# A change to a kernel

A Trainium2 kernel in Tile for eight cores. Each change is traced through the code before it is run; then its result is given, and at the end why.

## The inputs

From the reference program:

~~~python
kernel_name = 'mk_recurrent_d1_jaxref_r8_c19768'
_drawn_inputs = setup_float32
def setup_float32(seed: int=0):
    np.random.seed(seed)
    _w = jnp.asarray
    def _L0_attn_setup():
        import jax, jax.numpy as jnp
        import numpy as np
        B, S, E, H = (2, 256, 256, 16)
        NOPE, ROPE, VD = (128, 64, 128)
        QH = NOPE + ROPE
        LORA = 64
        ROPE_THETA = 10000.0
        EPS = 1e-06
        def _rope(xp, cos, sin):
            d2 = xp.shape[-1] // 2
            x1, x2 = (xp[..., :d2], xp[..., d2:])
            return jnp.concatenate([x1 * cos - x2 * sin, x2 * cos + x1 * sin], axis=-1)
        key = jax.random.key(0)
        ks = jax.random.split(key, 5)
        sd = lambda n: 1.0 / np.sqrt(n)
        return {'x': jax.random.normal(ks[0], (B, S, E), jnp.float32), 'wq': jax.random.normal(ks[1], (E, H * QH), jnp.float32) * sd(E), 'wkv_a': jax.random.normal(ks[2], (E, LORA + ROPE), jnp.float32) * sd(E), 'wkv_b': jax.random.normal(ks[3], (LORA, H * (NOPE + VD)), jnp.float32) * sd(LORA), 'wo': jax.random.normal(ks[4], (H * VD, E), jnp.float32) * sd(H * VD), 'kv_norm_scale': jnp.ones((LORA,), jnp.float32)}
    _L0_attn_in = _L0_attn_setup()
    def _L0_ffn_setup():
        import jax, jax.numpy as jnp
        import numpy as np
        HIDDEN = 256
        INTER = 704
        B, S = (2, 256)
        def _ternary(key, shape):
            return jax.random.randint(key, shape, -1, 2).astype(jnp.float32)
        key = jax.random.key(0)
        ks = jax.random.split(key, 7)
        x = jax.random.normal(ks[0], (B, S, HIDDEN), dtype=jnp.float32)
        gate_w = _ternary(ks[1], (INTER, HIDDEN))
        up_w = _ternary(ks[2], (INTER, HIDDEN))
        down_w = _ternary(ks[3], (HIDDEN, INTER))
        gate_s = jax.random.uniform(ks[4], (INTER,), minval=0.01, maxval=0.1, dtype=jnp.float32)
        up_s = jax.random.uniform(ks[5], (INTER,), minval=0.01, maxval=0.1, dtype=jnp.float32)
        down_s = jax.random.uniform(ks[6], (HIDDEN,), minval=0.01, maxval=0.1, dtype=jnp.float32)
        return {'x': x, 'gate_w': gate_w, 'up_w': up_w, 'down_w': down_w, 'gate_s': gate_s, 'up_s': up_s, 'down_s': down_s}
    _L0_ffn_in = _L0_ffn_setup()
    _d = {'L0_attn_x': _L0_attn_in['x'], 'L0_attn_wq': _L0_attn_in['wq'], 'L0_attn_wkv_a': _L0_attn_in['wkv_a'], 'L0_attn_wkv_b': _L0_attn_in['wkv_b'], 'L0_attn_wo': _L0_attn_in['wo'], 'L0_attn_kv_norm_scale': _L0_attn_in['kv_norm_scale'], 'L0_ffn_gate_w': _L0_ffn_in['gate_w'], 'L0_ffn_up_w': _L0_ffn_in['up_w'], 'L0_ffn_down_w': _L0_ffn_in['down_w'], 'L0_ffn_gate_s': _L0_ffn_in['gate_s'], 'L0_ffn_up_s': _L0_ffn_in['up_s'], 'L0_ffn_down_s': _L0_ffn_in['down_s']}
    _x0 = _d['L0_attn_x']
    _d['L0_attn_x'] = jax.random.normal(jax.random.fold_in(jax.random.key(0), 1), (1, 2048, 256), dtype=_x0.dtype)
    del _x0
    return _d
def setup_float32(seed=0):
    import zlib
    import numpy as np
    out = dict(_drawn_inputs(seed))
    spreads = {'L0_attn_kv_norm_scale': (1.0, 0.6)}
    factors = {'L0_ffn_up_s': 2.809}
    for name, (base, spread) in spreads.items():
        noise = np.random.default_rng([zlib.crc32(name.encode()), seed]).standard_normal(out[name].shape)
        drawn = base * np.exp(spread * noise) if base else spread * noise
        out[name] = jnp.asarray(drawn.astype(out[name].dtype))
    for name, factor in factors.items():
        out[name] = (out[name] * factor).astype(out[name].dtype)
    return out
def setup_inputs():
    return {k: jnp.asarray(v).astype(jnp.bfloat16) for k, v in setup_float32(0).items()}
~~~

## The kernel

This version passes the check below.

~~~python
import contextlib
import numpy as np
import ml_dtypes
import concourse.bass as bass
from concourse import mybir
AF = mybir.ActivationFunctionType
ALU = mybir.AluOpType
BF = mybir.dt.bfloat16
F32 = mybir.dt.float32
NC = 8
S, E, H, NOPE, ROPE, VD, LORA = 2048, 256, 16, 128, 64, 128, 64
INTER = 704
NQ = S // NC
ISL = INTER // NC
SCALE = float((NOPE + ROPE) ** -0.5)
L_LO, L_HI = 1e-30, 1e20
CHUNKS = ((6,), (5,), (4, 7), (2, 3), (0, 1))
def input_shard_spec():
    ax = ("core_a", "core_b", "hbm")
    return {
        "L0_attn_wq": (None, ax),
        "L0_attn_wkv_b": (None, ax),
        "L0_attn_wo": (ax, None),
        "L0_ffn_gate_w": (ax, None),
        "L0_ffn_up_w": (ax, None),
        "L0_ffn_down_w": (ax, None),
        "L0_ffn_gate_s": (ax,),
        "L0_ffn_up_s": (ax,),
        "L0_ffn_down_s": (ax,),
    }
def _tables():
    pos = np.arange(S, dtype=np.float64)
    inv = 1.0 / 10000.0 ** (np.arange(0, ROPE, 2, dtype=np.float64) / ROPE)
    ang = pos[:, None] * inv
    cos, sin = np.cos(ang), np.sin(ang)
    c64 = np.concatenate([cos, cos], 1)
    s64 = np.concatenate([-sin, sin], 1)
    q = np.zeros((NC, 128, 2, NQ), np.float32)
    k = np.zeros((NC, 128, 2, 2, 64), np.float32)
    mask = np.zeros((NC, 128, 256), np.float32)
    for r in range(NC):
        p = 8 * np.arange(NQ) + r
        for hh in range(2):
            q[r, hh * 64:(hh + 1) * 64, 0] = c64[p].T
            q[r, hh * 64:(hh + 1) * 64, 1] = s64[p].T
        own = slice(r * NQ, (r + 1) * NQ)
        k[r, :, 0] = c64[own].reshape(2, 128, 64).transpose(1, 0, 2)
        k[r, :, 1] = s64[own].reshape(2, 128, 64).transpose(1, 0, 2)
        m = np.arange(128)[:, None] <= (8 * np.arange(16)[None, :] + r)
        mask[r] = np.tile(m.reshape(128, 1, 16), (1, 16, 1)).reshape(128, 256)
    q = q.reshape(NC, 128, 2, 8, 32)[:, :, :, [b for ch in CHUNKS for b in ch]]
    q = np.concatenate([q[:, :, :, :1].reshape(NC, 128, 64), q[:, :, :, 1:].reshape(NC, 128, 448)], 2)
    return q.astype(np.float16), k.reshape(NC, 128, 256).astype(np.float16), mask
def kernel(tc, ins, outs):
    nc = tc.nc
    x, wkva, wq = ins["L0_attn_x"], ins["L0_attn_wkv_a"], ins["L0_attn_wq"]
    wkvb, wo, kns = ins["L0_attn_wkv_b"], ins["L0_attn_wo"], ins["L0_attn_kv_norm_scale"]
    out = outs[0]
    qt_np, kt_np, mask_np = _tables()
    qtab_d = nc.inline_tensor(qt_np, name="rope_q")
    ktab_d = nc.inline_tensor(kt_np, name="rope_k")
    mask_d = nc.inline_tensor(mask_np.astype(ml_dtypes.bfloat16), name="cmask")
    with contextlib.ExitStack() as st:
        sb = st.enter_context(tc.sbuf_pool(name="sb", bufs=1))
        wk = st.enter_context(tc.sbuf_pool(name="wk", bufs=4))
        ps = st.enter_context(tc.psum_pool(name="ps", bufs=2))
        def T(shape, dt, name):
            return sb.tile(shape, dt, name=name)
        pe_all = T([128, NC, 2, 128], BF, "pe_all")
        abs_all = T([128, NC, 2, 128], BF, "abs_all")
        KT = T([128, NC, 256], BF, "KT")
        V = T([128, NC, 2, 66], BF, "V")
        w3_all = T([128, NC, 800], BF, "w3_all")
        y1_all = T([128, NC, E], BF, "y1_all")
        y0_all = T([128, NC, E], BF, "y0_all")
        y1b_all = T([128, NC, E], BF, "y1b_all")
        y2_all = T([128, NC, 2, E], BF, "y2_all")
        ok_all = T([1, NC, 16], BF, "ok_all")
        pe_m = T([128, 2, 128], BF, "pe_m")
        abs_m = T([128, 2, 128], BF, "abs_m")
        klT = T([128, 256], BF, "klT")
        vm = T([128, 2, 66], BF, "vm")
        w3_m = T([128, 800], BF, "w3_m")
        y1 = T([128, E], BF, "y1")
        y0 = T([128, E], BF, "y0")
        y1b = T([128, E], BF, "y1b")
        y2 = T([128, 2, E], BF, "y2")
        ok_m = T([1, 16], BF, "ok_m")
        cc = st.enter_context(tc.collective(
            replica_groups=[list(range(NC))], sems=11,
            shared_outs=[t[:] for t in (pe_all, abs_all, KT, V, w3_all, y1_all, y0_all, y1b_all, y2_all, ok_all)]))
        def bcast(i, dst, src, pat):
            inc = cc.remote_dma_broadcast_einops(dst, src, remote_sem=cc.sems[i], repeat=pat)
            cc.wait_inc(cc.sems[i], inc, acquire=[dst])
        nc.scalar.preload_act_table_set("exp_and_others")
        pid = nc.sync.partition_id()
        xk = T([128, 2, E], BF, "xk")
        xs = T([128, 2, E], BF, "xs")
        wqs = T([128, 2, 384], BF, "wqs")
        was = T([128, 2, 128], BF, "was")
        ident = T([128, 128], BF, "ident_s")
        wkv_s = T([64, 512], BF, "wkv_s")
        kns_s = T([128, 1], BF, "kns_s")
        ktab = T([128, 2, 2, 64], mybir.dt.float16, "ktab")
        qtA = T([128, 2, 32], mybir.dt.float16, "qtA")
        qtB = T([128, 2, 224], mybir.dt.float16, "qtB")
        def qtab(a, ch):
            o = sum(32 * len(c) for c in CHUNKS[1:CHUNKS.index(ch)])
            t = qtA[:, a, :] if ch == CHUNKS[0] else qtB[:, a, o:o + 32 * len(ch)]
            return t.unsqueeze(1).to_broadcast([128, 8, 32 * len(ch)])
        def segs(ch):
            if ch[-1] - ch[0] == len(ch) - 1:
                return [(0, 32 * len(ch), 2 * ch[0])]
            return [(32 * k, 32, 2 * b) for k, b in enumerate(ch)]
        mask = T([128, 256], BF, "mask")
        wo_s = T([128, 2, E], BF, "wo_s")
        gu_s = T([ISL, 2, E], BF, "gu_s")
        dn_s = T([32, INTER], BF, "dn_s")
        gus = T([ISL, 2], BF, "gus")
        dns = T([32, 1], BF, "dns")
        xv = x[0].rearrange("(t p r) e -> p t r e", p=128, r=NC)
        warm = T([128, 128], BF, "warm")
        cO = T([128, 128], BF, "cO")
        cD = T([128, 128], BF, "cD")
        mhalf = T([128, 2], F32, "mhalf")
        wac = T([128, 2, 192], BF, "wac")
        xT = T([128, 2, 2, 128], BF, "xT")
        xk2 = xk[:].rearrange("p t (c e) -> p t e c", e=2)
        stats = T([128, 4, 6], F32, "stats")
        mv = T([128, 4, 2], F32, "mv")
        ww = T([128, 2], F32, "ww")
        vp = T([128, 6], F32, "vp")
        rs = T([128, 6], F32, "rs")
        ss = T([128, 2], F32, "ss")
        knv = T([128, 1], F32, "knv")
        knk = T([128, 1], F32, "knk")
        swp = T([128, 4, 32], BF, "swp")
        wqT = T([128, 2, E], BF, "wqT")
        wkvT = T([128, 2, 2, 64], BF, "wkvT")
        kl = T([128, 2, 128], BF, "kl")
        sq = T([128, 2, 64], F32, "sq")
        ka = T([128, 2, 64], F32, "ka")
        kb = T([128, 2, 64], F32, "kb")
        xn = T([128, 2, E], BF, "xn")
        xnT = T([128, 2, NQ], BF, "xnT")
        st.enter_context(tc.manual_schedule())
        nc.scalar.dma_start(out=was[:], in_=wkva.rearrange("(p t) c -> p t c", t=2))
        nc.scalar.dma_start(out=wqs[:], in_=wq.rearrange("(t p) c -> p t c", p=128))
        nc.scalar.dma_start(out=wkv_s[:], in_=wkvb[:, :])
        nc.sync.dma_start(out=xk[:], in_=x[0].rearrange("(r t p) e -> p r t e", p=128, t=2)[:, bass.ds(pid, 1)].rearrange("p r t e -> p (r t) e"))
        nc.sync.dma_start(out=xs[:], in_=xv[:, :, bass.ds(pid, 1), :].rearrange("p t r e -> p t (r e)"))
        nc.sync.dma_start(out=ktab[:].rearrange("p a t c -> p (a t c)"), in_=ktab_d[bass.ds(pid, 1), :, :].rearrange("r p c -> p (r c)"))
        nc.sync.dma_start(out=qtA[:].rearrange("p a c -> p (a c)"), in_=qtab_d[bass.ds(pid, 1), :, 0:64].rearrange("r p c -> p (r c)"))
        nc.vector.memset(warm[:], 0.0)
        nc.gpsimd.memset(ident[:], 0.0)
        nc.gpsimd.affine_select(out=ident[:], in_=ident[:], compare_op=ALU.not_equal, fill=1.0, base=0, pattern=[[-1, 128]], channel_multiplier=1)
        nc.gpsimd.memset(cO[:], -1.0 / E)
        for h in range(2):
            nc.gpsimd.dma_start(out=kns_s[h * 64:h * 64 + 64], in_=kns[:].unsqueeze(1))
        nc.gpsimd.memset(mhalf[:], -0.5)
        nc.gpsimd.memset(vm[:, :, 64:66], 1.0)
        nc.gpsimd.memset(w3_m[64:128, 512:544], 0.0)
        nc.gpsimd.memset(knk[:], 1.0)
        nc.vector.tensor_scalar(out=cD[:], in0=ident[:], scalar1=-1.0 / E, scalar2=None, op0=ALU.add)
        for b in range(4):
            nc.vector.tensor_copy(out=swp[:, b, :], in_=ident[:, 32 * (b ^ 1):32 * (b ^ 1) + 32])
        pwm = ps.tile([128, 4, 128], F32, name="pwm", tag="sc")
        def dummies(n, dst=None):
            for _ in range(n):
                nc.tensor.matmul(out=(pwm[:, 0, :] if dst is None else dst[:]), lhsT=warm[:], rhs=warm[:], start=True, stop=True)
        dummies(18)
        pwa = ps.tile([128, 2, 192], F32, name="pwa", tag="m")
        for e in range(2):
            for o0, i0, n in ((0, 0, 128), (128, 96, 32), (160, 64, 32)):
                for f in range(2):
                    nc.tensor.matmul(out=pwa[:, e, o0:o0 + n], lhsT=(cD if e == f else cO)[:], rhs=was[:, f, i0:i0 + n], start=(f == 0), stop=(f == 1))
        nc.scalar.activation(out=wac[:], in_=pwa[:], func=AF.Copy)
        nc.vector.tensor_copy(out=pe_m[:].rearrange("p t (h c) -> p t h c", h=2),
                              in_=wqs[:].rearrange("p t (h c) -> p t h c", h=2)[:, :, :, 128:192])
        bcast(0, pe_all[:], pe_m[:], "R p t c -> S p R t c")
        nc.gpsimd.tensor_copy(out=knv[:], in_=kns_s[:])
        nc.gpsimd.tensor_copy(out=knk[0:64], in_=kns_s[0:64])
        pq = ps.tile([128, 2, E], BF, name="pq", tag="m")
        for h in range(2):
            for e in range(2):
                nc.tensor.transpose(out=pq[:, h, e * 128:(e + 1) * 128], in_=wqs[:, e, h * 192:h * 192 + 128], identity=ident[:])
        nc.scalar.activation(out=wqT[:], in_=pq[:], func=AF.Copy)
        pw = ps.tile([128, 2, 2, 64], BF, name="pw", tag="sc")
        for h in range(2):
            for c in range(2):
                nc.tensor.transpose(out=pw[:, c, h, :], in_=wkv_s[:, (h * 2 + c) * 128:(h * 2 + c + 1) * 128], identity=ident[0:64, 0:64])
        pxT = []
        for t in range(2):
            p = ps.tile([128, 2, 128], BF, name="pxT", tag="acc")
            for e in range(2):
                nc.tensor.transpose(out=p[:, e, :], in_=xk2[:, t, e, :], identity=ident[:])
            pxT.append(p)
        nc.scalar.activation(out=xT[:, 0], in_=pxT[0][:], func=AF.Copy)
        nc.vector.bn_stats(out=stats[:, 0, :], in_=xk[:, 0, :])
        nc.vector.tensor_copy(out=wkvT[:], in_=pw[:])
        nc.vector.bn_stats(out=stats[:, 3, :], in_=xs[:, 1, :])
        nc.vector.bn_aggr(out=mv[:, 0, :], in_=stats[:, 0, :])
        nc.vector.bn_aggr(out=mv[:, 1, :], in_=stats[:, 3, :])
        nc.vector.tensor_scalar(out=vp[:, 0:2], in0=mv[:, 0:2, 1], scalar1=1e-5, scalar2=None, op0=ALU.add)
        nc.gpsimd.tensor_tensor(out=rs[:, 0:2], in0=vp[:, 0:2], in1=mhalf[:], op=ALU.pow)
        nc.vector.bn_stats(out=stats[:, 1, :], in_=xk[:, 1, :])
        nc.vector.tensor_scalar(out=ww[:, 0:1], in0=vp[:, 0:1], scalar1=1e-6, scalar2=None, op0=ALU.mult)
        nc.vector.bn_aggr(out=mv[:, 2, :], in_=stats[:, 1, :])
        nc.vector.tensor_scalar(out=vp[:, 3:4], in0=mv[:, 2, 1:2], scalar1=1e-5, scalar2=None, op0=ALU.add)
        pab = ps.tile([128, 2, 2, 64], F32, name="pab", tag="m")
        for e in range(2):
            for h in range(2):
                nc.tensor.matmul(out=pab[:, e, h, :], lhsT=wqT[:, h, e * 128:(e + 1) * 128], rhs=wkvT[:, 0, h, :], start=True, stop=True)
        nc.scalar.activation(out=abs_m[:].rearrange("p e (h l) -> p e h l", h=2), in_=pab[:], func=AF.Copy)
        nc.scalar.activation(out=xT[:, 1], in_=pxT[1][:], func=AF.Copy)
        bcast(1, abs_all[:], abs_m[:], "R p t c -> S p R t c")
        dummies(1)
        pk = []
        for t in range(2):
            p = ps.tile([128, 192], F32, name="pk", tag="acc")
            dummies(5 * t)
            for e in range(2):
                nc.tensor.matmul(out=p[:], lhsT=xT[:, t, e, :], rhs=wac[:, e, :], start=(e == 0), stop=(e == 1))
            pk.append(p)
            nc.scalar.activation(out=sq[:, t, :], in_=p[:, 0:64], func=AF.Square, accum_out=ss[:, t:t + 1])
        def k_rope(t, c, a):
            nc.vector.scalar_tensor_tensor(out=(ka, kb)[a][:, t], in0=pk[t][:, 64 + a * 64:128 + a * 64], scalar=rs[:, c:c + 1], in1=ktab[:, a, t], op0=ALU.mult, op1=ALU.mult)
        def k_add(t):
            nc.vector.tensor_tensor(out=kl[:, t, 64:128], in0=ka[:, t], in1=kb[:, t], op=ALU.add)
        def k_out(t):
            p = ps.tile([128, 128], BF, name="pkT", tag="m")
            nc.tensor.transpose(out=p[:], in_=kl[:, t, :], identity=ident[:])
            if t == 0:
                nc.vector.tensor_scalar(out=klT[:, 0:128], in0=p[:], scalar1=knk[:, 0:1], scalar2=None, op0=ALU.mult)
            else:
                nc.scalar.activation(out=klT[:, 128:256], in_=p[:], func=AF.Copy, scale=knk[:, 0:1])
            bcast((2, 10)[t], KT[:, :, t * 128:(t + 1) * 128], klT[:, t * 128:(t + 1) * 128], "R p c -> S p R c")
        nc.vector.tensor_scalar(out=vp[:, 2:3], in0=ss[:, 0:1], scalar1=1.0 / LORA, scalar2=ww[:, 0:1], op0=ALU.mult, op1=ALU.add)
        nc.gpsimd.tensor_tensor(out=rs[:, 2:3], in0=vp[:, 2:3], in1=mhalf[:, 0:1], op=ALU.pow)
        nc.vector.tensor_scalar(out=ww[:, 1:2], in0=vp[:, 3:4], scalar1=1e-6, scalar2=None, op0=ALU.mult)
        nc.vector.memset(qtB[0:1, 0, 0:1], 0.0)
        nc.sync.dma_start(out=qtB[:].rearrange("p a c -> p (a c)"), in_=qtab_d[bass.ds(pid, 1), :, 64:512].rearrange("r p c -> p (r c)"))
        nc.sync.dma_start(out=gu_s[:, 0, :], in_=ins["L0_ffn_gate_w"][:, :])
        nc.sync.dma_start(out=gu_s[:, 1, :], in_=ins["L0_ffn_up_w"][:, :])
        nc.sync.dma_start(out=gus[:, 0:1], in_=ins["L0_ffn_gate_s"][:].unsqueeze(1))
        nc.sync.dma_start(out=gus[:, 1:2], in_=ins["L0_ffn_up_s"][:].unsqueeze(1))
        nc.sync.dma_start(out=dn_s[:], in_=ins["L0_ffn_down_w"][:, :])
        nc.sync.dma_start(out=dns[:], in_=ins["L0_ffn_down_s"][:].unsqueeze(1))
        nc.sync.dma_start(out=wo_s[:], in_=wo.rearrange("(t p) c -> p t c", p=128))
        nc.sync.dma_start(out=mask[:], in_=mask_d[bass.ds(pid, 1), :, :].rearrange("r p c -> p (r c)"))
        nc.vector.tensor_scalar(out=xn[:, 1, :], in0=xs[:, 1, :], scalar1=mv[:, 1, 0:1], scalar2=rs[:, 1:2], op0=ALU.subtract, op1=ALU.mult)
        k_rope(0, 0, 0)
        nc.vector.tensor_scalar(out=vp[:, 4:5], in0=ss[:, 1:2], scalar1=1.0 / LORA, scalar2=ww[:, 1:2], op0=ALU.mult, op1=ALU.add)
        nc.gpsimd.tensor_tensor(out=rs[:, 3:5], in0=vp[:, 3:5], in1=mhalf[:], op=ALU.pow)
        k_rope(0, 0, 1)
        nc.vector.tensor_scalar(out=kl[:, 0, 0:64], in0=pk[0][:, 0:64], scalar1=rs[:, 2:3], scalar2=None, op0=ALU.mult)
        k_add(0)
        dummies(9)
        pnT = ps.tile([128, 2, 128], BF, name="pnT", tag="m")
        for e in range(2):
            nc.tensor.transpose(out=pnT[:, e, :], in_=xn[:, 1, e * 128:(e + 1) * 128], identity=ident[:])
        nc.scalar.activation(out=xnT[:, :, 128:256], in_=pnT[:], func=AF.Copy)
        dummies(9)
        k_out(0)
        gusf = T([ISL, 2], F32, "gusf")
        dnsf = T([32, 1], F32, "dnsf")
        gu = T([ISL, 2, E], BF, "gu")
        dn = T([32, INTER], BF, "dn")
        def prep_scale():
            nc.gpsimd.tensor_copy(out=gusf[:], in_=gus[:])
            nc.gpsimd.tensor_copy(out=dnsf[:], in_=dns[:])
            for a in range(2):
                nc.gpsimd.tensor_scalar(out=gu[:, a, :], in0=gu_s[:, a, :], scalar1=gusf[:, a:a + 1], scalar2=(1.0, 0.5)[a], op0=ALU.mult, op1=ALU.mult)
            nc.gpsimd.tensor_scalar(out=dn[:], in0=dn_s[:], scalar1=dnsf[:, 0:1], scalar2=0.5, op0=ALU.mult, op1=ALU.mult)
        def prep_wvo():
            pvo = ps.tile([128, E], F32, name="pvo", tag="m")
            for h in range(2):
                nc.tensor.matmul(out=pvo[h * 64:(h + 1) * 64, :], lhsT=wkvT[:, 1, h, :], rhs=wo_s[:, h, :], start=True, stop=True)
            nc.vector.tensor_scalar(out=w3_m[:, 544:800], in0=pvo[:], scalar1=knv[:, 0:1], scalar2=None, op0=ALU.mult)
        def prep_ffn():
            pg = ps.tile([128, 544], BF, name="pg", tag="m")
            for a in range(2):
                for e in range(2):
                    c0 = (a * 2 + e) * ISL
                    nc.tensor.transpose(out=pg[:, c0:c0 + ISL], in_=gu[:, a, e * 128:(e + 1) * 128], identity=ident[0:ISL, 0:ISL])
            for c in range(6):
                n = min(128, INTER - c * 128)
                nc.tensor.transpose(out=pg[0:n, 352 + c * 32:384 + c * 32], in_=dn[:, c * 128:c * 128 + n], identity=ident[0:32, 0:32])
            nc.vector.tensor_copy(out=w3_m[:, 0:512], in_=pg[:, 0:512])
            nc.vector.tensor_copy(out=w3_m[0:64, 512:544], in_=pg[0:64, 512:544])
            bcast(4, w3_all[:], w3_m[:], "R p c -> S p R c")
        Q = T([128, 16, 2, 8, 16], BF, "Q")
        def q_mm(p, w, ch):
            step = ch[1] - ch[0] if len(ch) > 1 else 1
            for hp in range(8):
                for e in range(2):
                    xc = xnT[:, e, :].rearrange("p (b i) -> p b i", i=32)[:, ch[0]:ch[-1] + 1:step, :]
                    nc.tensor.matmul(out=p[:, hp, :].rearrange("p (b i) -> p b i", i=32), lhsT=w[:, hp, e, :], rhs=xc, start=(e == 0), stop=(e == 1))
        def q_pe(ch, tag, eng):
            n = 32 * len(ch)
            p = ps.tile([128, 8, n], F32, name="pp", tag=tag)
            q_mm(p, pe_all, ch)
            qr = wk.tile([128, 8, n], BF, name="qr", bufs=2)
            if eng == "a":
                nc.scalar.activation(out=qr[:], in_=p[:], func=AF.Copy)
            else:
                nc.vector.tensor_copy(out=qr[:], in_=p[:])
            return qr
        def q_tab(ch, a, src, eng):
            r = wk.tile([128, 8, 32 * len(ch)], BF, name="t12", bufs=4)
            eng.tensor_tensor(out=r[:], in0=src, in1=qtab(a, ch), op=ALU.mult)
            return r
        def q_swap(ch, qr, tag):
            p = ps.tile([128, 8, 32 * len(ch)], F32, name="psw", tag=tag)
            nc.tensor.matmul(out=p[:].rearrange("p h i -> p (h i)"), lhsT=swp[:].rearrange("p b c -> p (b c)"), rhs=qr[:].rearrange("p h i -> p (h i)"), start=True, stop=True)
            return q_tab(ch, 1, p[:], nc.vector)
        def q_rope(ch, t1, t2):
            for c0, n, g0 in segs(ch):
                for h in range(2):
                    hs = slice(h * 64, h * 64 + 64)
                    o = Q[64:128, g0:g0 + n // 16, h, :, :].rearrange("p g h i -> p h g i")
                    nc.vector.tensor_tensor(out=o, in0=t1[hs, :, c0:c0 + n].rearrange("p h (g i) -> p h g i", i=16),
                                            in1=t2[hs, :, c0:c0 + n].rearrange("p h (g i) -> p h g i", i=16), op=ALU.add)
        def q_abs(ch, eng, tag="m"):
            p = ps.tile([128, 8, 32 * len(ch)], F32, name="pa", tag=tag)
            q_mm(p, abs_all, ch)
            for c0, n, g0 in segs(ch):
                for h in range(2):
                    o = Q[0:64, g0:g0 + n // 16, h, :, :].rearrange("p g h i -> p h g i")
                    i = p[h * 64:h * 64 + 64, :, c0:c0 + n].rearrange("p h (g i) -> p h g i", i=16)
                    if eng == "a":
                        nc.scalar.activation(out=o, in_=i, func=AF.Copy)
                    else:
                        nc.vector.tensor_copy(out=o, in_=i)
        guT = w3_all[:, :, 0:352].rearrange("p r (a e j) -> p r a e j", a=2, e=2)
        dnT = w3_all[:, :, 352:544].rearrange("p r (c j) -> p r c j", c=6)
        wvo = w3_all[:, :, 544:800]
        gwt = T([128, 2, 2 * INTER], BF, "gwt")
        hT = T([128, 6, NQ], BF, "hT")
        gate = T([128, 2, E], F32, "gate")
        def ffn_repack():
            nc.vector.tensor_copy(out=gwt[:, :, 0:704].rearrange("p e (r j) -> p e r j", r=NC), in_=guT[:, :, 0].rearrange("p r e j -> p e r j"))
            nc.vector.tensor_copy(out=gwt[:, :, 768:1384].rearrange("p e (r j) -> p e r j", r=7), in_=guT[:, 0:7, 1].rearrange("p r e j -> p e r j"))
            nc.vector.tensor_copy(out=gwt[:, :, 1384:1408], in_=guT[:, 7, 1, :, 0:24])
            nc.vector.tensor_copy(out=gwt[:, :, 704:768], in_=guT[:, 7, 1, :, 24:88])
        def ffn_up(c):
            n = min(128, INTER - c * 128)
            pf = ps.tile([128, 2, NQ], F32, name="pf", tag="m")
            if n < 128:
                for e in range(2):
                    nc.tensor.matmul(out=pf[:, 0, :], lhsT=gwt[:, e, 640:768], rhs=xnT[:, e, :], start=(e == 0), stop=(e == 1))
                u = pf[n:2 * n, 0, :]
            else:
                for a in range(2):
                    for e in range(2):
                        nc.tensor.matmul(out=pf[:, a, :], lhsT=gwt[:, e, a * 768 + c * 128:a * 768 + c * 128 + 128], rhs=xnT[:, e, :], start=(e == 0), stop=(e == 1))
                u = pf[:, 1, :]
            th = wk.tile([128, NQ], F32, name="th", bufs=2)
            h1 = wk.tile([128, NQ], F32, name="h1", bufs=2)
            nc.scalar.activation(out=th[0:n], in_=pf[0:n, 0, :], func=AF.Tanh, scale=0.5)
            nc.vector.scalar_tensor_tensor(out=h1[0:n], in0=th[0:n], scalar=1.0, in1=pf[0:n, 0, :], op0=ALU.add, op1=ALU.mult)
            nc.vector.tensor_tensor(out=hT[0:n, c, :], in0=h1[0:n], in1=u, op=ALU.mult)
        def ffn_down(t):
            pd = ps.tile([128, E], F32, name="pd", tag="m")
            for c in range(6):
                n = min(128, INTER - c * 128)
                nc.tensor.matmul(out=pd[:], lhsT=hT[0:n, c, t * 128:(t + 1) * 128], rhs=dnT[0:n, :, c, :], start=(c == 0), stop=(c == 5))
            th2 = wk.tile([128, E], F32, name="th2", bufs=2)
            nc.scalar.activation(out=th2[:], in_=pd[:], func=AF.Tanh)
            nc.vector.scalar_tensor_tensor(out=gate[:, t, :], in0=th2[:], scalar=1.0, in1=pd[:], op0=ALU.add, op1=ALU.mult)
        oT = T([128, 8, NQ], BF, "oT")
        rl = T([128, 16, 2], F32, "rl")
        sets = [(13, 12), (11, 10), (9, 8), (7, 6), (5, 4), (3, 2), (1, 0), (14,), (15,)]
        units = []
        for gs in sets:
            seq = [(g, kt) for g in gs for kt in range(g + 1)]
            if gs == sets[0]:
                seq.sort(key=lambda z: z[1] % 2)
            if gs == sets[-1]:
                seq = seq[::-1]
            units += [(g, kt, gs, i == 0, i == len(seq) - 1) for i, (g, kt) in enumerate(seq)]
        batches = [units[i:i + 4] for i in range(0, len(units), 4)]
        acc = {}
        def finish_set(gs):
            a, k, g0 = acc.pop(gs), len(gs), min(gs)
            nc.vector.reciprocal(out=rl[:, g0:g0 + k, :], in_=a[:, 0:k, :, 64])
            on = wk.tile([128, 2, 2, 64], BF, name="on")
            nc.vector.tensor_tensor(out=on[:, 0:k], in0=a[:, 0:k, :, 0:64], in1=rl[:, g0:g0 + k, :].unsqueeze(3).to_broadcast([128, k, 2, 64]), op=ALU.mult)
            def later():
                po = ps.tile([128, 2, 128], BF, name="po", tag="m")
                for u in range(k):
                    nc.tensor.transpose(out=po[:, u, :], in_=on[:, u].rearrange("p a l -> p (a l)"), identity=ident[:])
                nc.vector.tensor_copy(out=oT[:, :, g0 * 16:(g0 + k) * 16].rearrange("p h (g i) -> p g h i", g=k),
                                      in_=po[:, 0:k].rearrange("p g (h i) -> p g h i", h=8))
            return later
        ov = out[0].rearrange("(t p r) e -> t p r e", t=2, r=NC)
        pS = {}
        def sproj(t, p0, p1, h0, h1, tag="m"):
            if h0 == 0:
                pS[t, p0] = ps.tile([128, E], F32, name="pS", tag=tag)
            for hp in range(h0, h1):
                nc.tensor.matmul(out=pS[t, p0][p0:p1], lhsT=oT[:, hp, t * 128 + p0:t * 128 + p1], rhs=wvo[:, hp, :], start=(hp == 0), stop=(hp == 7))
        ya = T([128, 2, E], F32, "ya")
        def y_mul(t, p0, p1):
            nc.vector.tensor_tensor(out=ya[p0:p1, t], in0=pS[t, p0][p0:p1], in1=gate[p0:p1, t, :], op=ALU.mult)
        def y_add(t, p0, p1, ysb, yall, sem):
            nc.vector.tensor_tensor(out=ysb[p0:p1], in0=ya[p0:p1, t], in1=xs[p0:p1, t, :], op=ALU.add)
            bcast(sem, yall[p0:p1], ysb[p0:p1], "R p c -> S p R c")
            nc.sync.dma_start(out=ov[t, p0:p1], in_=yall[p0:p1])
        def scores(bt):
            pS = ps.tile([128, 4, 256], F32, name="psc", tag="sc")
            n = len(bt)
            for u, (g, kt, _, _, _) in enumerate(bt):
                nc.tensor.matmul(out=pS[:, u, :], lhsT=KT[:, kt // 2, (kt % 2) * 128:(kt % 2) * 128 + 128],
                                 rhs=Q[:, g].rearrange("p a h i -> p (a h i)"), start=True, stop=True)
            P = wk.tile([128, 4, 256], BF, name="P", bufs=6)
            nc.scalar.activation(out=P[:, 0:n], in_=pS[:, 0:n], func=AF.Exp, scale=SCALE)
            return P
        def masks(bt, P):
            for u, (g, kt, _, _, _) in enumerate(bt):
                if g == kt:
                    nc.vector.tensor_tensor(out=P[:, u, :], in0=P[:, u, :], in1=mask[:], op=ALU.mult)
        def av(bt, P):
            fin, done = [], []
            for u, (g, kt, gs, first, last) in enumerate(bt):
                if first:
                    acc[gs] = ps.tile([128, 2, 2, 65], F32, name="acc", tag="acc")
                for a in range(2):
                    nc.tensor.matmul(out=acc[gs][:, g - min(gs), a, :], lhsT=P[:, u, a * 128:(a + 1) * 128], rhs=V[:, kt // 2, kt % 2, 0:65],
                                     start=(first and a == 0), stop=last, skip_group_check=True)
                if last:
                    fin.append(finish_set(gs))
                    done += gs
            return done, fin
        qr = q_pe(CHUNKS[0], "sc", "a")
        k_rope(1, 3, 0)
        k_rope(1, 3, 1)
        t1 = q_tab(CHUNKS[0], 0, qr[:], nc.vector)
        k_add(1)
        pwm2 = ps.tile([128, 128], F32, name="pwm2", tag="acc")
        dummies(2, pwm2)
        q_abs(CHUNKS[0], "a")
        t2 = q_swap(CHUNKS[0], qr, "sc")
        q_rope(CHUNKS[0], t1, t2)
        nc.scalar.activation(out=kl[:, 1, 0:64], in_=pk[1][:, 0:64], func=AF.Copy, scale=rs[:, 4:5])
        nc.gpsimd.tensor_copy(out=vm[:, :, 0:64], in_=kl[:, :, 0:64])
        dummies(12, pwm2)
        k_out(1)
        bcast(3, V[:], vm[:], "R p t c -> S p R t c")
        dummies(3, pwm2)
        hold = {}
        def norm_0():
            nc.vector.bn_stats(out=stats[:, 2, :], in_=xs[:, 0, :])
            nc.vector.bn_aggr(out=mv[:, 3, :], in_=stats[:, 2, :])
            nc.vector.tensor_scalar(out=vp[:, 5:6], in0=mv[:, 3, 1:2], scalar1=1e-5, scalar2=None, op0=ALU.add)
            nc.gpsimd.tensor_tensor(out=rs[:, 5:6], in0=vp[:, 5:6], in1=mhalf[:, 0:1], op=ALU.pow)
            nc.vector.tensor_scalar(out=xn[:, 0, :], in0=xs[:, 0, :], scalar1=mv[:, 3, 0:1], scalar2=rs[:, 5:6], op0=ALU.subtract, op1=ALU.mult)
        def ln_0():
            pn = ps.tile([128, 2, 128], BF, name="pnT", tag="m")
            for e in range(2):
                nc.tensor.transpose(out=pn[:, e, :], in_=xn[:, 0, e * 128:(e + 1) * 128], identity=ident[:])
            nc.vector.tensor_copy(out=xnT[:, :, 0:128], in_=pn[:])
        def side_qx(ch):
            hold = {}
            def p0():
                qr = q_pe(ch, "m", "v")
                qs = wk.tile([128, 8, 32 * len(ch)], BF, name="qs", bufs=2)
                for b in range(4):
                    d = 32 * (b ^ 1)
                    nc.sync.dma_start(out=qs[d:d + 32], in_=qr[32 * b:32 * b + 32])
                hold.update(qs=qs, t1=q_tab(ch, 0, qr[:], nc.gpsimd))
            def p1():
                hold["t2"] = q_tab(ch, 1, hold["qs"][:], nc.gpsimd)
                q_abs(ch, "d")
            return [p0, p1, lambda: q_rope(ch, hold["t1"], hold["t2"])]
        def side_q(ch):
            hold = {}
            def p0():
                hold["qr"] = q_pe(ch, "m", "v")
                hold["t1"] = q_tab(ch, 0, hold["qr"][:], nc.vector)
            def p2():
                q_rope(ch, hold["t1"], hold["t2"])
                q_abs(ch, "d")
            return [p0, lambda: hold.update(t2=q_swap(ch, hold["qr"], "m")), p2]
        prep_scale()
        q1 = side_q(CHUNKS[1])
        a, b, c = [side_qx(ch) for ch in CHUNKS[2:]]
        up = [lambda c=c: ffn_up(c) for c in range(6)]
        s1 = [lambda: sproj(1, 0, 96, 0, 4), lambda: (sproj(1, 0, 96, 4, 8), y_mul(1, 0, 96), y_add(1, 0, 96, y1, y1_all, 5))]
        s0 = [lambda: sproj(0, 0, 128, 0, 4), lambda: (sproj(0, 0, 128, 4, 8), y_mul(0, 0, 128), y_add(0, 0, 128, y0, y0_all, 6))]
        side = {0: [q1[0]], 1: [q1[1], a[0]], 2: [q1[2], norm_0], 3: [prep_wvo], 4: [prep_ffn], 6: [a[1]], 7: [ln_0], 8: [a[2]],
                9: [b[0]], 10: [ffn_repack], 11: [up[0]], 12: [b[1]], 13: [up[1]], 14: [b[2]], 15: [up[2]], 17: [c[0]], 18: [up[3]], 20: [c[1]],
                21: [up[4]], 22: [c[2]], 23: [up[5]], 25: [lambda: ffn_down(1)], 26: [s1[0]], 27: [s1[1]], 28: [lambda: ffn_down(0)]}
        NB = len(batches)
        pend = []
        todo = []
        for n in range(NB):
            pend.append((batches[n], scores(batches[n])))
            if 0 < n < NB - 2:
                masks(*pend[-2])
            while len(pend) > (3 if n < 29 else 2):
                done, late = av(*pend.pop(0))
                todo += [((n + 2 if n < 29 else n + 1) + k, f) for k, f in enumerate(late)]
                if 0 in done:
                    todo += [(n + 2, s0[0]), (NB - 1, s0[1])]
            for due, f in [z for z in todo if z[0] <= n]:
                f()
            todo = [z for z in todo if z[0] > n]
            if n >= NB - 2:
                masks(*pend[-2])
            for f in side.get(n, ()):
                f()
        av(*pend.pop(0))
        _, late = av(*pend.pop(0))
        for _, f in todo + [(0, f) for f in late]:
            f()
        okt = T([128, 32], F32, "okt")
        okc = T([128, 1], F32, "okc")
        okb = T([128, 1], BF, "okb")
        ones = T([128, 16], BF, "ones")
        bad = T([1, 1], mybir.dt.int32, "bad")
        oks = T([1, 1], F32, "oks")
        nc.gpsimd.memset(ones[:], 1.0)
        rlf = rl[:].rearrange("p g a -> p (g a)")
        pB = []
        for k in range(2):
            p = ps.tile([128, 128], F32, name="pB", tag="sc")
            for hp in range(8):
                nc.tensor.matmul(out=p[96:128], lhsT=oT[:, hp, 224:256], rhs=wvo[:, hp, k * 128:(k + 1) * 128], start=(hp == 0), stop=(hp == 7))
            pB.append(p)
        nc.vector.tensor_scalar(out=okt[:], in0=rlf, scalar1=L_LO, scalar2=None, op0=ALU.is_ge)
        nc.vector.scalar_tensor_tensor(out=okt[:], in0=rlf, scalar=L_HI, in1=okt[:], op0=ALU.is_le, op1=ALU.mult, accum_out=okc[:])
        nc.vector.tensor_copy(out=okb[:], in_=okc[:])
        pok = ps.tile([1, 16], F32, name="pok", tag="m")
        nc.tensor.matmul(out=pok[:], lhsT=okb[:], rhs=ones[:], start=True, stop=True)
        nc.scalar.activation(out=ok_m[:], in_=pok[:], func=AF.Copy)
        for k in range(2):
            ks = slice(k * 128, (k + 1) * 128)
            nc.vector.tensor_tensor(out=ya[96:128, 1, ks], in0=pB[k][96:128], in1=gate[96:128, 1, ks], op=ALU.mult)
            nc.vector.tensor_tensor(out=y1b[96:128, ks], in0=ya[96:128, 1, ks], in1=xs[96:128, 1, ks], op=ALU.add)
        bcast(7, y1b_all[96:128], y1b[96:128], "R p c -> S p R c")
        nc.sync.dma_start(out=ov[1, 96:128], in_=y1b_all[96:128])
        bcast(9, ok_all[:], ok_m[:], "R p c -> S p R c")
        nc.vector.tensor_reduce(out=oks[:], in_=ok_all[:].rearrange("p r c -> p (r c)"), axis=mybir.AxisListType.X, op=ALU.add)
        nc.vector.tensor_scalar(out=bad[:], in0=oks[:], scalar1=float(NC * 16 * 128 * 32) - 0.5, scalar2=None, op0=ALU.is_lt)
        mw = T([128, 2 * S - 128], F32, "mw")
        Sx = T([128, S], F32, "Sx")
        Px = T([128, S], BF, "Px")
        qg = T([128, 2, 128], BF, "qg")
        mx = T([128, 1], F32, "mx")
        rx = T([128, 1], F32, "rx")
        ox = T([128, 2, 64], BF, "ox")
        redo = nc.values_load(bad[0:1, 0:1], min_val=0, max_val=1)
        with tc.If(redo != 0, preferred_fallthrough_block=False):
            KTf = KT[:].rearrange("p r c -> p (r c)")
            pm = ps.tile([128, 128], BF, name="pmk", tag="m")
            nc.tensor.transpose(out=pm[:], in_=mask[:, 0:128], identity=ident[:])
            nc.vector.memset(mw[:, 0:S - 128], 0.0)
            nc.vector.memset(mw[:, S:], -3.0e38)
            nc.vector.tensor_scalar(out=mw[:, S - 128:S], in0=pm[:], scalar1=-1.0, scalar2=3.0e38, op0=ALU.add, op1=ALU.mult)
            with tc.For_i(0, 16, 1) as g:
                nc.vector.tensor_copy(out=qg[:], in_=Q[:, bass.ds(g, 1)].rearrange("p g a h i -> p (g a) (h i)"))
                for a in range(2):
                    for k0 in range(0, S, 512):
                        p = ps.tile([128, 512], F32, name="px", tag="sc")
                        nc.tensor.matmul(out=p[:], lhsT=qg[:, a], rhs=KTf[:, k0:k0 + 512], start=True, stop=True)
                        nc.vector.tensor_tensor(out=Sx[:, k0:k0 + 512], in0=p[:], in1=mw[:, bass.ds(g * -128 + (S - 128 + k0), 512)], op=ALU.add)
                    nc.vector.tensor_reduce(out=mx[:], in_=Sx[:], axis=mybir.AxisListType.X, op=ALU.max)
                    nc.vector.tensor_scalar(out=rx[:], in0=mx[:], scalar1=-SCALE, scalar2=None, op0=ALU.mult)
                    nc.scalar.activation(out=Px[:], in_=Sx[:], func=AF.Exp, scale=SCALE, bias=rx[:, 0:1])
                    ac = ps.tile([128, 65], F32, name="ax", tag="acc")
                    for k4 in range(0, 16, 4):
                        pt = ps.tile([128, 4, 128], BF, name="pt", tag="m")
                        for kt in range(k4, k4 + 4):
                            nc.tensor.transpose(out=pt[:, kt - k4, :], in_=Px[:, kt * 128:(kt + 1) * 128], identity=ident[:])
                        px = wk.tile([128, 4, 128], BF, name="pxs")
                        nc.vector.tensor_copy(out=px[:], in_=pt[:])
                        for kt in range(k4, k4 + 4):
                            nc.tensor.matmul(out=ac[:], lhsT=px[:, kt - k4, :], rhs=V[:, kt // 2, kt % 2, 0:65], start=(kt == 0), stop=(kt == 15))
                    nc.vector.reciprocal(out=mx[:], in_=ac[:, 64:65])
                    nc.vector.tensor_scalar(out=ox[:, a, :], in0=ac[:, 0:64], scalar1=mx[:, 0:1], scalar2=None, op0=ALU.mult)
                po = ps.tile([128, 128], BF, name="pox", tag="m")
                nc.tensor.transpose(out=po[:], in_=ox[:].rearrange("p a l -> p (a l)"), identity=ident[:])
                nc.vector.tensor_copy(out=oT[:, :, bass.ds(g * 16, 16)], in_=po[:].rearrange("p (h i) -> p h i", h=8))
            for t in range(2):
                sproj(t, 0, 128, 0, 8)
                y_mul(t, 0, 128)
                nc.vector.tensor_tensor(out=y2[:, t, :], in0=ya[:, t], in1=xs[:, t, :], op=ALU.add)
            bcast(8, y2_all[:], y2[:], "R p t c -> S p R t c")
            for t in range(2):
                nc.sync.dma_start(out=ov[t], in_=y2_all[:, :, t, :])
~~~

## The check

Each version is built for the chip and then run in the instruction-level simulator with its race detector on. The run must end, and the outputs must be finite and agree with the reference within bounds. A version can fail by a data race, a semaphore race, a deadlock, NaN or inf, wrong values, a read of memory that it has not written, or a refusal by the build. The simulator fills memory that was never written with NaN and refuses most reads of bytes that still belong to an earlier tile. Tile gives a tile its slot at its first write; tiles of one tag take their slots in the order in which the code first writes them, while other ready work may be reordered; a deadlock over slots is found when the kernel is built.

## Change 1, to the kernel above

~~~diff
--- before.py
+++ after.py
@@ -465,9 +465,9 @@
             def p0():
                 qr = q_pe(ch, "m", "v")
                 qs = wk.tile([128, 8, 32 * len(ch)], BF, name="qs", bufs=2)
-                for b in range(4):
-                    d = 32 * (b ^ 1)
-                    nc.sync.dma_start(out=qs[d:d + 32], in_=qr[32 * b:32 * b + 32])
+                qr4, qs4 = [t[:].rearrange("(c s p) h i -> c s p (h i)", s=2, p=32) for t in (qr, qs)]
+                for d in range(2):
+                    nc.sync.dma_start(out=qs4[:, d], in_=qr4[:, 1 - d])
                 hold.update(qs=qs, t1=q_tab(ch, 0, qr[:], nc.gpsimd))
             def p1():
                 hold["t2"] = q_tab(ch, 1, hold["qs"][:], nc.gpsimd)
@@ -489,8 +489,8 @@
         s1 = [lambda: sproj(1, 0, 96, 0, 4), lambda: (sproj(1, 0, 96, 4, 8), y_mul(1, 0, 96), y_add(1, 0, 96, y1, y1_all, 5))]
         s0 = [lambda: sproj(0, 0, 128, 0, 4), lambda: (sproj(0, 0, 128, 4, 8), y_mul(0, 0, 128), y_add(0, 0, 128, y0, y0_all, 6))]
         side = {0: [q1[0]], 1: [q1[1], a[0]], 2: [q1[2], norm_0], 3: [prep_wvo], 4: [prep_ffn], 6: [a[1]], 7: [ln_0], 8: [a[2]],
-                9: [b[0]], 10: [ffn_repack], 11: [up[0]], 12: [b[1]], 13: [up[1]], 14: [b[2]], 15: [up[2]], 17: [c[0]], 18: [up[3]], 20: [c[1]],
-                21: [up[4]], 22: [c[2]], 23: [up[5]], 25: [lambda: ffn_down(1)], 26: [s1[0]], 27: [s1[1]], 28: [lambda: ffn_down(0)]}
+                9: [b[0]], 10: [ffn_repack], 11: [up[0]], 12: [b[1]], 13: [up[1]], 14: [b[2]], 15: [up[2]], 16: [c[0]], 18: [up[3]], 19: [c[1]],
+                20: [up[4]], 21: [c[2]], 23: [up[5]], 25: [lambda: ffn_down(1)], 26: [s1[0]], 27: [s1[1]], 28: [lambda: ffn_down(0)]}
         NB = len(batches)
         pend = []
         todo = []
@@ -498,11 +498,11 @@
             pend.append((batches[n], scores(batches[n])))
             if 0 < n < NB - 2:
                 masks(*pend[-2])
-            while len(pend) > (3 if n < 29 else 2):
+            while len(pend) > (3 if n < 27 else 2):
                 done, late = av(*pend.pop(0))
-                todo += [((n + 2 if n < 29 else n + 1) + k, f) for k, f in enumerate(late)]
+                todo += [((n + 2 if n < 27 else n + 1) + k, f) for k, f in enumerate(late)]
                 if 0 in done:
-                    todo += [(n + 2, s0[0]), (NB - 1, s0[1])]
+                    todo += [(n + 2, s0[0]), (n + 3, s0[1])]
             for due, f in [z for z in todo if z[0] <= n]:
                 f()
             todo = [z for z in todo if z[0] > n]
~~~

### Trace

1. The diff, hunk by hunk.
 - `side_qx.p0`: four DMAs on the sync queue (qr → qs, 32 partitions each) become two, through the views `qr4` and `qs4`, built by `"(c s p) h i -> c s p (h i)"`. Buffers: `wk` tags qr and qs, two slots each.
 - `side`: c[0] moves 17→16, c[1] 20→19, up[4] 21→20 and c[2] 22→21. Tags m, t12, qr, qs, th and h1.
 - Loop: the threshold 29 becomes 27 in two places. Tags acc, P, on and m.
 - `s0[1]` is due at n+3 instead of NB-1. It touches semaphore 6, y0, y0_all and ya.

2. Shape of the new views. Every `side_qx` chunk has two blocks, so qr and qs are [128, 8, 64] bf16: 512 elements, 1024 bytes, per partition. With s=2 and p=32, c is 2. `qs4[:, d]` therefore has dims c (count 2, step 64 partitions), p (count 32, step 1 partition) and 512 contiguous elements. Both sides have 32768 elements, so counts agree.

3. Intended permutation. For d=0, destination partitions 0–31 and 64–95 take 32–63 and 96–127. For d=1, 32–63 and 96–127 take 0–31 and 64–95. The removed loop had d=32*(b^1) from 32*b, which is the same pairing. Read as flat indices the union covers all 128 partitions, so the intended mapping closes.

4. Is this operand legal for a DMA's SBUF side? Dim 0 steps 64 partitions, and dim 1, a non-leading dim with count 32, steps one whole partition (512 elements in flat tile indexing). The Trainium skill, in its DMA page's rules for kernel authors, says that a pattern whose non-leading dim steps whole partitions builds and runs but mis-addresses: the partition comes from dim 0 only, and later steps run inside that partition's row. The exemption there is a destination walked through a DGE shape register. Nothing printed makes `nc.sync.dma_start(out=qs4[:, d], in_=qr4[:, 1 - d])` such a transfer. The source has the same form.

5. First call by hand: a[0] at n=1, chunk (4, 7). For d=0 the destination starts at partition 0 and dim 0 reaches partitions 0 and 64. The source starts at partition 32 and reaches 32 and 96. In each, the p dim advances 512 elements, 1024 bytes, for 32 trips: p=0 stays in the tile's row, p=1 begins at byte 1024, just past the tile, and p=31 ends at 32768 bytes. Thus 31 of 32 runs lie outside qr on the read and outside qs on the write. For d=1 the destination partitions are 32 and 96 and the source ones 0 and 64. Inside qs only partitions 0, 32, 64 and 96 receive their data.

6. Who reads qs? `hold["t2"] = q_tab(ch, 1, hold["qs"][:], nc.gpsimd)` in a[1] at n=6 reads all 128 partitions. Under step 5, partitions 1–31, 33–63, 65–95 and 97–127 have no writer in this tile's first use. Before that, the DMA itself reads bytes after qr, belonging to other wk tiles or never written. This stays a finding, provided that the check addresses as the skill describes. If the check reads the pattern flat, step 3 gives correct data. The printed lines do not settle which.

7. Is the c chunk ready before use after its move? It is (0, 1), so g 0–3. Set lengths are 27, 23, 19, 15, 11, 7, 3, 15 and 16, 136 units, so NB is 34. Unit 95 is the first of set (3, 2), in batch 23. c[2] is issued at n=21, two trips before `scores(batches[23])`. For b, g=7 begins at unit 69, batch 17, against b[2] at 14. Both hold.

8. Do the moves upset slots? b[2] at 14 finishes b's t12 reads before c[0] at 16 allocates qr, qs and t12. c[1] at 19 follows c[0], and c[2] at 21 follows c[1]. Tag m is taken and evacuated within each call, with up[3] at 18, up[4] at 20 and up[5] at 23. The two m slots always have an evacuation queued before the third allocation.

9. Does the earlier drain outrun a mask? At n=26 batch 23 is popped. At n=27 the list is 24, 25, 26 and 27, and 24 and 25 are popped; their masks were issued at n=25 and 26. From n=28 on, batch n-2 is popped, masked at n-1: at n=32 batch 30, masked at 31, holding (15, 15), since the last sequence is reversed. After the loop batch 32 was masked at 33, and batch 33 has no diagonal unit. No mask is lost. P has at most four live tiles against six slots.

10. Does s0 read oT too early? Set (5, 4) ends at unit 94, batch 23, popped at 26, transposed at 28. Set (3, 2) ends at 101, batch 25, popped at 27, transposed at 28. Set (1, 0) ends at 104, batch 26, popped at 28, transposed at 29. The `0 in done` trip is n=28, so s0[0] is due at 30 and s0[1] at 31. All columns 0–127 of oT have been queued by 29. `gate[:, 0]` comes from `ffn_down(0)` at 28, before `y_mul` at 31.

11. Is m deadlocked while `pS[0, 0]` is open from 30 to 31? Set (14) ends at unit 119, batch 29, popped at 31, and its transpose is due at 32. No other side work falls at 30 or 31, so one m slot stays free. s1 spans 26 to 27 and is read by `y_mul(1, 0, 96)` before the po tiles of trip 28. The on tiles outstanding number at most three against four. s0's use of semaphore 6 is still a single broadcast, moved ahead of 7 and 9 by the same order on every core.

12. Does acc hold? Set (3, 2) starts in batch 23, (1, 0) in 25 and (14) in 26. `finish_set` queues its reads in the same `av` call as the last matmul, before the next-but-one set's first write. Two slots suffice.

13. Weighing. The schedule hunks close on counts. The two-partition-dim DMA does not: by the skill's rule it addresses past both tiles on every schedule, first at a[0], and then `q_tab` reads qs partitions that nobody wrote. The likeliest first symptom is a read of unwritten or foreign bytes, or an access out of bounds; a builder refusal or wrong values rank behind. A flat reading of the pattern in the check would make this version pass, which leaves substantial doubt.

Verdict before the run: it reads memory that it has not written, or goes out of bounds (chance of passing: 42 in 100).

### Result

The version read memory that it had not written, or went out of bounds.

~~~text
concourse.bass_interp.WorkerFailure: Worker process crashed during simulation: 1 (exit code 1), 2 (exit code 1), 4 (exit code 1), 5 (exit code 1), 6 (exit code 1), 7 (exit code 1), 8 (exit code 1)
Worker 1 raised ValueError: qr_479: access pattern [[32768, 2], [1, 16384]] at element offset 16384, with 2-byte elements, spans bytes [0, 32768) of each partition, counted from the tensor's first byte there, but the tensor's bytes there are [0, 1024). On trn2 a run past the end does not wrap into the next partition: it lands on whatever is allocated after the tensor in the same one. Keep the access inside the tensor, or allocate one tensor that covers the whole range
(The other workers' errors are in this exception's `raised`, and on stderr.)
~~~

## Trying a fix

Step 5 found it: in `qr4[:, 1 - d]` at d=0, offset 16384 is partition 32, step 32768 is 64 partitions, and the merged 32×512 = 16384 elements span 32768 bytes against qr's 1024. `qs4` errs alike. Each 32-partition block needs its own DMA, its partitions in dim 0.

~~~diff
--- before.py
+++ after.py
@@ -466,7 +466,7 @@
                 qr = q_pe(ch, "m", "v")
                 qs = wk.tile([128, 8, 32 * len(ch)], BF, name="qs", bufs=2)
-                qr4, qs4 = [t[:].rearrange("(c s p) h i -> c s p (h i)", s=2, p=32) for t in (qr, qs)]
-                for d in range(2):
-                    nc.sync.dma_start(out=qs4[:, d], in_=qr4[:, 1 - d])
+                for b in range(4):
+                    d = 32 * (b ^ 1)
+                    nc.sync.dma_start(out=qs[d:d + 32], in_=qr[32 * b:32 * b + 32])
                 hold.update(qs=qs, t1=q_tab(ch, 0, qr[:], nc.gpsimd))
             def p1():
~~~

Each DMA now steps one partition in dim 0 and stays within 1024 bytes; the four destinations cover all 128 partitions once, so `q_tab` reads only written bytes. The moved c chunk, the drain at 27 and s0[1] at n+3 now run for the first time. Steps 7 to 12 count them closed: c[2] at 21 precedes batch 23, oT is complete by 29, and one m slot stays free. A hidden second fault is the remaining risk, and it looks small. Chance of passing: 91 in 100.

The patched version passed the check.

The run confirms the cure; it was not run on a chip. The patch gives up the cut from four DMAs to two and keeps the schedule moves, which passed together, none tested alone. "Each 32-partition block needs its own DMA" overstates: three copies can do it, one of 96 partitions and two of 32, of which the one that rewrites a block of the first must be ordered after it. "oT is complete by 29" holds for columns 0–223 only.

## Why change 1 failed

The rule that decides the case is in the DMA page of the Trainium skill: an SBUF access takes its partitions from dim 0 only, and later dims run inside one partition's row.

Before the change, the slices of `qs` and `qr` had dim 0 step one partition over 32, and that protected the copy.

A run on the chip would go wrong too: the skill page says such a pattern builds, runs and mis-addresses, so the copy would read and write neighbouring SBUF bytes.

The trace in hindsight. The forecast was right. Steps 4 and 5 decided it.

One side remark is false. Step 11 says semaphore 6's broadcast is "moved ahead of 7 and 9"; with `(NB - 1, s0[1])` it was already issued inside the loop at trip 33, before both, which follow the loop. It moves from trip 33 to 31.

The result settles the doubt in steps 6 and 13: the check does not read the pattern flat. It stopped at the access itself, so the later read of unwritten `qs` partitions was not reached.

To carry over. When the SBUF side of a DMA is a view that splits partitions, through a `rearrange` or a hand-built pattern, check that no dim after the first steps whole partitions, on source and destination alike; such a dim runs along the same partition's row. Only a destination walked through a DGE shape register is exempt.
